# A change to a kernel

A Trainium2 kernel in raw Bass. Each change is traced through the code before it is run; then its result is given, and at the end why.

## The inputs

From the reference program:

~~~python
kernel_name = 'mk_adj_resnorm_d2_adj_r2_e01957'
_drawn_inputs = setup_inputs
def setup_inputs(seed: int=0):
    np.random.seed(seed)
    _w = jnp.asarray
    def _rec_inputs():
        import jax
        import jax.numpy as jnp
        _gk = jax.random.key(seed)
        x = -0.0002928 + 1 * jax.random.normal(jax.random.fold_in(_gk, 1), (2048, 512), jnp.float32)
        _a = jax.random.bernoulli(jax.random.fold_in(_gk, 2), 0.000976562, (2048, 2048))
        _a = jnp.logical_or(_a, jnp.swapaxes(_a, -1, -2))
        _a = jnp.logical_or(_a, jnp.eye(2048, dtype=bool))
        _af = _a.astype(jnp.float32)
        adj = _af
        return (x, adj)
    x, adj = _rec_inputs()
    def _L0_gnn_setup():
        import jax, jax.numpy as jnp
        import numpy as np
        N = 2048
        D_IN = 512
        H = 16
        DH = D_IN // H
        ALPHA = 0.2
        MASK_VAL = -65500.0
        key = jax.random.key(seed)
        ks = jax.random.split(key, 7)
        x = jax.random.normal(ks[0], (N, D_IN), dtype=jnp.float32)
        adj = jax.random.randint(ks[1], (N, N), 0, 2).astype(jnp.float32)
        s = 1.0 / np.sqrt(D_IN)
        W_seq = jax.random.normal(ks[2], (D_IN, D_IN), dtype=jnp.float32) * s
        a1 = jax.random.normal(ks[3], (DH,), dtype=jnp.float32) / np.sqrt(DH)
        a2 = jax.random.normal(ks[4], (DH,), dtype=jnp.float32) / np.sqrt(DH)
        W_out = jax.random.normal(ks[5], (D_IN, D_IN), dtype=jnp.float32) * s
        b_out = jax.random.normal(ks[6], (D_IN,), dtype=jnp.float32) * 0.01
        return {'x': x, 'adj': adj, 'W_seq': W_seq, 'a1': a1, 'a2': a2, 'W_out': W_out, 'b_out': b_out}
    _L0_gnn_all = _L0_gnn_setup()
    _L0_gnn_in = {k: v for k, v in _L0_gnn_all.items() if k in ('W_seq', 'a1', 'a2', 'W_out', 'b_out')}
    del _L0_gnn_all
    def _L1_gnn_setup():
        import jax, jax.numpy as jnp
        import numpy as np
        N = 4096
        IN_FEATURES = 512
        OUT_FEATURES = 512
        key = jax.random.key(seed)
        k_x, k_adj, k_w, k_b = jax.random.split(key, 4)
        x = jax.random.normal(k_x, (N, IN_FEATURES), dtype=jnp.float32)
        adj = jax.random.uniform(k_adj, (N, N), dtype=jnp.float32)
        stdv = 1.0 / np.sqrt(OUT_FEATURES)
        weight = jax.random.uniform(k_w, (IN_FEATURES, OUT_FEATURES), dtype=jnp.float32, minval=-stdv, maxval=stdv)
        bias = jax.random.uniform(k_b, (OUT_FEATURES,), dtype=jnp.float32, minval=-stdv, maxval=stdv)
        return {'x': x, 'adj': adj, 'weight': weight, 'bias': bias}
    _L1_gnn_all = _L1_gnn_setup()
    _L1_gnn_in = {k: v for k, v in _L1_gnn_all.items() if k in ('weight', 'bias')}
    del _L1_gnn_all
    return {'x': x, 'adj': adj, 'L0_gnn_W_seq': _L0_gnn_in['W_seq'], 'L0_gnn_a1': _L0_gnn_in['a1'], 'L0_gnn_a2': _L0_gnn_in['a2'], 'L0_gnn_W_out': _L0_gnn_in['W_out'], 'L0_gnn_b_out': _L0_gnn_in['b_out'], 'L1_gnn_weight': _L1_gnn_in['weight'], 'L1_gnn_bias': _L1_gnn_in['bias']}
def setup_inputs(seed=0):
    import zlib
    import numpy as np
    out = dict(_drawn_inputs(seed))
    spreads = {}
    factors = {'L0_gnn_b_out': 3.896, 'L1_gnn_bias': 3.878}
    for name, (base, spread) in spreads.items():
        noise = np.random.default_rng([zlib.crc32(name.encode()), seed]).standard_normal(out[name].shape)
        drawn = base * np.exp(spread * noise) if base else spread * noise
        out[name] = jnp.asarray(drawn.astype(out[name].dtype))
    for name, factor in factors.items():
        out[name] = (out[name] * factor).astype(out[name].dtype)
    return out
~~~

## The kernel

This version passes the check below. Parts that the changes do not touch are left out, as marked.

~~~python
import concourse.bass as bass
from concourse import mybir
from contextlib import ExitStack
P = 128
N = 2048
D = 512
H = 16
DH = D // H
T = N // P
KC = D // P
HALVES = 2
TH = T // HALVES
NH = N // HALVES
C = DH + 1
CV = 2 * C
CW = 2 * CV
PAIRS = H // 2
CH = 4
NCH = T // CH
BANK = 512
TB = BANK // CW
AG = [(0, 6), (6, 11), (11, 16)]
SLOPE = 0.2
STEEP = 2.0 ** 40
UP = 64.0
FP8_ONE = 56
EPS = 1e-5
fp32, fp16, bf16 = mybir.dt.float32, mybir.dt.float16, mybir.dt.bfloat16
fp8, u8, u32 = mybir.dt.float8e4, mybir.dt.uint8, mybir.dt.uint32
ALU = mybir.AluOpType
ACT = mybir.ActivationFunctionType
AX = mybir.AxisListType
def spread(ap, shape):
    return ap.to_broadcast(shape)
def project_nodes(nc, x, adj, w, a1, a2, s1_rows, adjT, hid, V, AB, S2):
    ctx = ExitStack()
    with ctx:
        def sb(name, shape, dt):
            return ctx.enter_context(nc.sbuf_tensor(name, shape, dt))
        def pb(name, shape, dt):
            return ctx.enter_context(nc.psum_tensor(name, shape, dt))
        def sem(name):
            return ctx.enter_context(nc.semaphore(name))
        WX = D + 2 * H
        at = sb("at", [P, 2, N], fp32)
        XB = N // D
        xt = at[:].rearrange("p u (q d) -> p (u q) d", q=XB)
        ab = sb("ab", [P, 2, N], bf16)
        parts = hid[:].rearrange("p t h c -> p (t h c)").bitcast(fp16)[:, 0:2 * T * D].rearrange(
            "p (w t k n) -> p w t k n", w=2, t=T, k=KC)
        xh, xl = parts[:, 0], parts[:, 1]
        wf = sb("wf", [P, KC, WX], fp32)
        wp = sb("wp", [P, H, DH], fp32)
        wh = sb("wh", [P, KC, WX], fp16)
        wl = sb("wl", [P, KC, WX], fp16)
        av = sb("av", [P, 2, DH], fp32)
        sc = sb("sc", [P, T, 2, H], fp32)
        srow = ab[0:2 * H, :, :].rearrange("p u n -> p (u n)").bitcast(fp32)
        gmx = sb("gmx", [2 * H, 1], fp32)
        grow = sb("grow", [1, 2 * H], fp32)
        ones = sb("ones", [1, P], fp32)
        G = sb("G", [P, 2 * H], fp32)
# ... lines 63 to 65 left out
        F = sb("F", [P, 2, T, H], fp32)
        vt = wf[:].rearrange("p k n -> p (k n)")[:, 0:2 * H * CV].rearrange("p (u h a c) -> p u h a c", u=2, h=H, a=2)
        idf = sb("idf", [P, P], fp32)
        idb = sb("idb", [P, P], bf16)
        pxt = [pb(f"pxt{u}", [P, KC, P], fp32) for u in range(2)]
        psq = [pb(f"psq{u}", [P, D], fp32) for u in range(2)]
        psc = [pb(f"psc{u}", [P, 2 * H], fp32) for u in range(2)]
        pat = [pb(f"pat{u}", [P, TH, P], bf16) for u in range(2)]
        rows = [psq[0][0:2 * H, :], psq[1][0:2 * H, :],
                pxt[0][0:2 * H].rearrange("h a b -> h (a b)"), pxt[1][0:2 * H].rearrange("h a b -> h (a b)")]
        w_loaded = sem("w_loaded")
        a_loaded = sem("a_loaded")
        x_loaded = [sem(f"x_loaded{u}") for u in range(2)]
        adj_loaded = [sem(f"adj_loaded{u}") for u in range(2)]
        ones_set = sem("ones_set")
        ident_ready = sem("ident_ready")
        w_prod = sem("w_prod")
        w_step = sem("w_step")
        w_high = sem("w_high")
        w_split = sem("w_split")
        x_turned = sem("x_turned")
        x_high = sem("x_high")
        x_split = sem("x_split")
        scored = sem("scored")
        score_out = sem("score_out")
        score_turned = sem("score_turned")
        row_out = sem("row_out")
        row_max = sem("row_max")
        max_turned = sem("max_turned")
        max_row = sem("max_row")
        max_spread = sem("max_spread")
        g_ready = sem("g_ready")
        row_stored = sem("row_stored")
# ... lines 99 to 101 left out
        cast_low = sem("cast_low")
        cast_high = sem("cast_high")
        adj_turned = sem("adj_turned")
        adj_out = sem("adj_out")
        projected = sem("projected")
        scaled = sem("scaled")
        v_high = sem("v_high")
        v_split = sem("v_split")
        pool_passed = sem("pool_passed_a")
        BODY = 2 * XB
        block = ctx.enter_context(nc.Block())
        @block.sync
        def _(sp):
            sp.dma_start(wf[:, :, 0:D], w.rearrange("(k p) n -> p k n", p=P)).then_inc(w_loaded, 16)
            sp.dma_start(av[:, 0, :], a1[None, :].to_broadcast([P, DH])).then_inc(a_loaded, 16)
            sp.dma_start(av[:, 1, :], a2[None, :].to_broadcast([P, DH])).then_inc(a_loaded, 16)
            for b in range(T // XB):
                u = b % 2
                if b >= 2:
                    sp.wait_ge(x_turned, XB * (b - 1))
                sp.dma_start(xt[:, u * XB:(u + 1) * XB, :],
                             x[b * XB:(b + 1) * XB, :, :].rearrange("q p d -> p q d")).then_inc(x_loaded[u], 16)
            def load(t, u, first):
                if first:
                    sp.wait_ge(x_turned, T - XB * (1 - u))
                else:
                    sp.wait_ge(cast_low, t - 1)
                    sp.wait_ge(cast_high, t - 1)
                sp.dma_start(at[:, u, :], adj[t, :, :]).then_inc(adj_loaded[u], 16)
            for u in range(2):
                load(u, u, True)
            with sp.Fori(1, T // 2) as i:
                for u in range(2):
                    load(2 * i + u, u, False)
            sp.wait_ge(row_stored, 16)
        @block.gpsimd
        def _(pool):
            nc.gpsimd.memset(idf[:], 1.0).then_inc(ones_set, 1)
            nc.gpsimd.memset(idb[:], 1.0).then_inc(ones_set, 1)
            nc.gpsimd.memset(ones[:], 1.0).then_inc(ones_set, 1)
            pool.wait_ge(ones_set, 3)
            for m in (idf, idb):
                nc.gpsimd.affine_select(out=m[:], in_=m[:], compare_op=ALU.is_equal, fill=0.0, base=0,
                                        pattern=[[-1, P]], channel_multiplier=1).then_inc(ident_ready, 1)
            pool.wait_ge(row_out, 4)
            pool.wait_ge(row_max, 1)
            pool.wait_ge(row_stored, 16)
            def cast(t, u, i, first):
                pool.wait_ge(adj_loaded[u], 16 * i + 16)
                if not first:
                    pool.wait_ge(adj_turned, 2 * t - 2).then_inc(pool_passed, 1)
                nc.gpsimd.tensor_copy(ab[:, u, NH:N], at[:, u, NH:N]).then_inc(cast_high, 1)
            for u in range(2):
                cast(u, u, 0, True)
            with pool.Fori(1, T // 2) as i:
                for u in range(2):
                    cast(2 * i + u, u, i, False)
        @block.scalar
        def _(act):
            act.wait_ge(w_step, 2 * KC)
            nc.scalar.activation(wh[:], wf[:], ACT.Copy, scale=UP).then_inc(w_high, 1)
            with act.Fori(0, T // BODY) as i:
                for v in range(BODY):
                    t = BODY * i + v
                    act.wait_ge(x_turned, t + 1)
                    nc.scalar.activation(xh[:, t], pxt[v % 2][:], ACT.Copy).then_inc(x_high, 1)
            for b in range(4):
                act.wait_ge(score_turned, b + 1)
                nc.scalar.activation(srow[:, b * BANK:(b + 1) * BANK], rows[b], ACT.Copy).then_inc(row_out, 1)
            act.wait_ge(row_out, 4)
            act.dma_start(s1_rows[:, :], srow[0:H, :]).then_inc(row_stored, 16)
            act.wait_ge(exp_in, 1)
            nc.scalar.activation(F[:, 0], tt[:], ACT.Exp).then_inc(exp_out, 1)
            nc.scalar.activation(F[:, 1], tt[:], ACT.Exp, scale=SLOPE).then_inc(exp_out, 1)
            act.wait_ge(e_step, 4)
            nc.scalar.activation(ea[:], ea[:], ACT.Exp).then_inc(exp_out, 1)
            with act.Fori(0, T // 2) as i:
                for u in range(2):
                    t = 2 * i + u
                    act.wait_ge(scaled, 2 * t + 2)
                    nc.scalar.activation(V[:, :, t, 0:CV], vt[:, u].rearrange("p h a c -> p h (a c)"),
                                         ACT.Copy).then_inc(v_high, 1)
                    for f in range(2):
                        act.wait_ge(adj_turned, 2 * t + f + 1)
                        nc.scalar.activation(adjT[:, t, f * TH:(f + 1) * TH, :], pat[f][:], ACT.Copy,
                                             scale=float(FP8_ONE)).then_inc(adj_out, 1)
        @block.vector
        def _(dve):
            nc.vector.memset(G[:, 0:1], 0.0).then_inc(x_split, 2)
            nc.vector.memset(G[:, 1:2], 0.0).then_inc(score_out, 2)
            dve.wait_ge(w_loaded, 16)
            dve.wait_ge(a_loaded, 32)
            for k in range(KC):
                for s in range(2):
                    if k or s:
                        dve.wait_ge(w_step, 2 * k + s)
                    nc.vector.tensor_tensor(wp[:], wf[:, k, 0:D].rearrange("p (h d) -> p h d", h=H),
                                            spread(av[:, s:s + 1, :], [P, H, DH]), ALU.mult).then_inc(w_prod, 1)
                    dve.wait_ge(w_prod, 2 * k + s + 1)
                    nc.vector.tensor_reduce(wf[:, k, D + s * H:D + (s + 1) * H], wp[:], AX.X,
                                            ALU.add).then_inc(w_step, 1)
            dve.wait_ge(w_high, 1)
            nc.vector.scalar_tensor_tensor(wl[:], wf[:], UP, wh[:], ALU.mult, ALU.subtract).then_inc(w_split, 1)
            with dve.Fori(0, T // BODY) as i:
                for v in range(BODY):
                    t = BODY * i + v
                    dve.wait_ge(x_high, t + 1)
                    nc.vector.tensor_tensor(xl[:, t], pxt[v % 2][:], xh[:, t], ALU.subtract).then_inc(x_split, 1)
                for v in range(BODY):
                    t = BODY * i + v
                    dve.wait_ge(scored, t + 1)
                    nc.vector.tensor_scalar(sc[:, t].rearrange("p s h -> p (s h)"), psc[v % 2][:], 1.0 / UP, None,
                                            ALU.mult).then_inc(score_out, 1)
            dve.wait_ge(row_out, 4)
            nc.vector.tensor_reduce(gmx[:], srow, AX.X, ALU.max).then_inc(row_max, 1)
            dve.wait_ge(max_turned, 1)
            nc.vector.tensor_copy(grow[:], psc[0][0:1, :]).then_inc(max_row, 1)
            dve.wait_ge(score_out, 2 + T)
            nc.vector.tensor_scalar(S2[:, :, 0, :], sc[:, :, 1, :].rearrange("p t h -> p h t"), -1.0, None, ALU.mult)
            nc.vector.tensor_scalar(S2[:, :, 1, :], sc[:, :, 1, :].rearrange("p t h -> p h t"), STEEP, None, ALU.mult)
            dve.wait_ge(max_spread, 1)
            nc.vector.tensor_copy(G[:], psc[1][:]).then_inc(g_ready, 1)
            dve.wait_ge(g_ready, 1)
            g = spread(G[:, None, H:2 * H], [P, T, H])
            nc.vector.tensor_tensor(tt[:], sc[:, :, 1, :], g, ALU.subtract).then_inc(exp_in, 1)
            dve.wait_ge(exp_out, 2)
            nc.vector.tensor_tensor(tt[:], sc[:, :, 0, :], g, ALU.add).then_inc(e_step, 1)
            dve.wait_ge(e_step, 1)
            nc.vector.scalar_tensor_tensor(lr[:], tt[:], SLOPE, tt[:], ALU.mult, ALU.max).then_inc(e_step, 1)
            dve.wait_ge(e_step, 2)
            nc.vector.tensor_tensor(ea[:, 0], tt[:], lr[:], ALU.subtract).then_inc(e_step, 1)
            nc.vector.scalar_tensor_tensor(ea[:, 1], tt[:], SLOPE, lr[:], ALU.mult, ALU.subtract).then_inc(e_step, 1)
            dve.wait_ge(row_stored, 16)
            def low(t, u):
                dve.wait_ge(v_high, t + 1)
                nc.vector.tensor_tensor(V[:, :, t, CV:CW], vt[:, u].rearrange("p h a c -> p h (a c)"),
                                        V[:, :, t, 0:CV], ALU.subtract).then_inc(v_split, 1)
            def slot(t, u, i, first, second):
                dve.wait_ge(adj_loaded[u], 16 * i + 16)
                if not first and not second:
                    dve.wait_ge(adj_turned, 2 * t - 2)
                nc.vector.tensor_copy(ab[:, u, 0:NH], at[:, u, 0:NH]).then_inc(cast_low, 1)
                if not first:
                    low(t - 1, 1 - u)
                dve.wait_ge(projected, t + 1)
                if not first and not second:
                    dve.wait_ge(v_split, t - 1)
                nc.vector.tensor_tensor(vt[:, u, :, :, 0:DH],
                                        spread(psq[u][:].rearrange("p (h d) -> p h d", h=H)[:, :, None, :],
                                               [P, H, 2, DH]),
                                        spread(F[:, :, t, :].rearrange("p a h -> p h a")[:, :, :, None],
                                               [P, H, 2, DH]), ALU.mult).then_inc(scaled, 1)
                nc.vector.tensor_scalar(vt[:, u, :, :, DH], F[:, :, t, :].rearrange("p a h -> p h a"), UP, None,
                                        ALU.mult).then_inc(scaled, 1)
            slot(0, 0, 0, True, False)
            slot(1, 1, 0, False, True)
            dve.wait_ge(exp_out, 3)
            nc.vector.tensor_copy(AB[:, :, 0, :], ea[:, 0])
            nc.vector.tensor_scalar(AB[:, :, 1, :], ea[:, 1], -1.0, None, ALU.mult)
            with dve.Fori(1, T // 2) as i:
                for u in range(2):
                    slot(2 * i + u, u, i, False, False)
            low(T - 1, 1)
        @block.tensor
        def _(pe):
            PARTS = ((xh, wh), (xh, wl), (xl, wh))
            pe.wait_ge(ident_ready, 2)
            with pe.Fori(0, T // BODY) as i:
                for v in range(BODY):
                    t = BODY * i + v
                    if v % XB == 0:
                        pe.wait_ge(x_loaded[v // XB], 16 * i + 16)
                    pe.wait_ge(x_split, t + 1)
                    for k in range(KC):
                        last = nc.tensor.transpose(pxt[v % 2][:, k, :], xt[:, v, k * P:(k + 1) * P], idf[:])
                    last.then_inc(x_turned, 1)
                pe.wait_ge(w_split, 1)
                for v in range(BODY):
                    t = BODY * i + v
                    pe.wait_ge(x_split, t + 3)
                    pe.wait_ge(score_out, t + 1)
                    for k in range(KC):
                        for m, (lhs, rhs) in enumerate(PARTS):
                            last = nc.tensor.matmul(psc[v % 2][:], lhs[:, t, k, :], rhs[:, k, D:WX],
                                                    start=(k == 0 and m == 0), stop=(k == KC - 1 and m == 2))
                    last.then_inc(scored, 1)
            for t in range(T):
                pe.wait_ge(score_out, t + 3)
                ins = nc.tensor.transpose(rows[t // 4][:, (t % 4) * P:(t % 4 + 1) * P],
                                          sc[:, t].rearrange("p s h -> p (s h)"), idf[:])
                if t % 4 == 3:
                    ins.then_inc(score_turned, 1)
            pe.wait_ge(row_max, 1)
            nc.tensor.transpose(psc[0][0:1, :], gmx[:], idf[0:2 * H, 0:2 * H]).then_inc(max_turned, 1)
            pe.wait_ge(max_row, 1)
            nc.tensor.matmul(psc[1][:], ones[:], grow[:], start=True, stop=True).then_inc(max_spread, 1)
            def slot(t, u, first, very_first):
                if not first:
                    pe.wait_ge(scaled, 2 * t - 2)
                for k in range(KC):
                    for m, (lhs, rhs) in enumerate(PARTS):
                        last = nc.tensor.matmul(psq[u][:], lhs[:, t, k, :], rhs[:, k, 0:D],
                                                start=(k == 0 and m == 0), stop=(k == KC - 1 and m == 2))
                last.then_inc(projected, 1)
                pe.wait_ge(cast_low, t + 1)
                pe.wait_ge(cast_high, t + 1)
                for f in range(2):
                    if not very_first:
                        pe.wait_ge(adj_out, 2 * t + f - 1)
                    for b in range(TH):
                        c = (f * TH + b) * P
                        last = nc.tensor.transpose(pat[f][:, b, :], ab[:, u, c:c + P], idb[:])
                    last.then_inc(adj_turned, 1)
            slot(0, 0, True, True)
            slot(1, 1, True, False)
            with pe.Fori(1, T // 2) as i:
                for u in range(2):
                    slot(2 * i + u, u, False, False)
def attend(nc, s1_rows, adjT, V, AB, S2, hid):
    ctx = ExitStack()
    with ctx:
        def sb(name, shape, dt):
            return ctx.enter_context(nc.sbuf_tensor(name, shape, dt))
        def pb(name, shape, dt):
            return ctx.enter_context(nc.psum_tensor(name, shape, dt))
        def sem(name):
            return ctx.enter_context(nc.semaphore(name))
# ... lines 329 to 356 left out
        ITER = HALVES * PAIRS
# ... lines 358 to 360 left out
        def _(sp):
            def load(it, half, p, first):
                for a in range(2):
                    g = 2 * it + a
                    if not first:
                        sp.wait_ge(masked, NCH * (g - 1))
                    sp.dma_start(s1b[a][:], s1_rows[bass.ds(2 * p + a, 1), bass.ds(half * NH, NH)]
                                 .to_broadcast([P, NH])).then_inc(head_in[a], 16)
                    sp.dma_start(s2c[a][:], S2[:, 2 * p + a, :, :]).then_inc(head_in[a], 16)
                    if not first:
                        sp.wait_ge(head_done, g - 1)
                    sp.dma_start(vcur[a][:], V[:, 2 * p + a, :, :]).then_inc(v_in[a], 16)
                    if a == 0:
                        if not first:
                            sp.wait_ge(plain_done, 3 * it)
                        sp.dma_start(tile[:], adjT[:, it, :, :]).then_inc(tile_in, 16)
            load(0, 0, 0, True)
            with sp.Fori(1, PAIRS) as p:
                load(p, 0, p, False)
            with sp.Fori(0, PAIRS) as p:
                load(p + PAIRS, 1, p, False)
        @block.scalar
        def _(act):
            def evict(g, a, first):
                act.wait_ge(head_done, g + 1)
                if not first:
                    act.wait_ge(joined, g)
                nc.scalar.activation(esum[a][:, 0:2 * TB, :].rearrange("p (b t) c -> p b (t c)", b=2),
                                     pe_e[a][:, 0:2, 0:TB * CW], ACT.Copy).then_inc(head_out, 1)
                nc.scalar.activation(esum[a][:, 2 * TB:TH, :].rearrange("p t c -> p (t c)"),
                                     pe_e[a][:, 2, 0:(TH - 2 * TB) * CW], ACT.Copy).then_inc(head_out, 1)
            def slots(it, first):
                for a in range(2):
                    g = 2 * it + a
                    act.wait_ge(head_in[a], 32 * it + 32)
                    if not first:
                        act.wait_ge(head_done, g - 1).then_inc(act_passed, 1)
                    for c in range(NCH):
                        for j in range(CH * c + CH // 2, CH * (c + 1)):
                            ins = nc.scalar.activation(edge[a][:, j, :].bitcast(fp8), s1b[a][:], ACT.Sigmoid,
                                                       bias=s2c[a][:, 1, j:j + 1], scale=STEEP, saturate=False)
                        ins.then_inc(act_sign, 1)
                    if not (first and a == 0):
                        evict(g - 1, 1 - a, first)
            slots(0, True)
            with act.Fori(1, ITER) as it:
                slots(it, False)
            evict(2 * ITER - 1, 1, False)
        @block.vector
        def _(dve):
            def evict_plain(n, k):
                h0, h1 = AG[k]
                dve.wait_ge(plain_done, n + 1)
                nc.vector.tensor_copy(asum[:, h0:h1, :].rearrange("p h c -> p (h c)"),
                                      pe_a[k % 2][:, 0:(h1 - h0) * CV]).then_inc(plain_out, 1)
            def slots(it, half, first):
                for a in range(2):
                    g = 2 * it + a
                    dve.wait_ge(head_in[a], 32 * it + 32)
                    if not first:
                        dve.wait_ge(head_done, g - 1)
                    def sign(c):
                        for j in range(CH * c, CH * c + CH // 2):
                            ins = nc.vector.tensor_scalar(edge[a][:, j, :], s1b[a][:], s2c[a][:, 0, j:j + 1],
                                                          float(FP8_ONE), ALU.is_gt, ALU.mult)
                        ins.then_inc(dve_sign, 1)
                    sign(0)
                    for c in range(NCH):
                        if c + 1 < NCH:
                            sign(c + 1)
                        dve.wait_ge(act_sign, NCH * g + c + 1)
                        dve.wait_ge(dve_sign, NCH * g + c + 1)
                        e = edge[a][:, CH * c:CH * (c + 1), :].rearrange("p j (t i) -> p j t i", t=TH).bitcast(u32)
                        m = adjT[:, half * TH:(half + 1) * TH, CH * c:CH * (c + 1), :].rearrange(
                            "p t j i -> p j t i").bitcast(u32)
                        nc.vector.tensor_tensor(e, e, m, ALU.bitwise_and).then_inc(masked, 1)
                    if a == 1:
                        if not first:
                            dve.wait_ge(joined_a, it)
                        evict_plain(3 * it, 0)
                    elif not first:
                        evict_plain(3 * it - 2, 1)
                        evict_plain(3 * it - 1, 2)
            slots(0, 0, True)
            with dve.Fori(1, PAIRS) as p:
                slots(p, 0, False)
            with dve.Fori(0, PAIRS) as p:
                slots(p + PAIRS, 1, False)
            evict_plain(3 * ITER - 2, 1)
            evict_plain(3 * ITER - 1, 2)
        @block.tensor
        def _(pe):
            def plain_sum(it, k, first):
                h0, h1 = AG[k]
                if k == 2 or not first:
                    pe.wait_ge(plain_out, 3 * it + (0, -1, 1)[k]).then_inc(pe_passed, 1)
                if k == 0:
                    pe.wait_ge(tile_in, 16 * it + 16).then_inc(pe_passed, 1)
                for j in range(T):
                    ins = nc.tensor.matmul(pe_a[k % 2][:, 0:(h1 - h0) * CV], tile[:, j, :].bitcast(fp8),
                                           V[:, h0:h1, j, :].rearrange("p h (w c) -> p h w c", w=2)[:, :, :, C:CV],
                                           start=(j == 0), stop=(j == T - 1))
                ins.then_inc(plain_done, 1)
            def slots(it, first):
                for a in range(2):
                    g = 2 * it + a
                    pe.wait_ge(v_in[a], 16 * it + 16)
                    if not first:
                        pe.wait_ge(head_out, 2 * g - 2)
                    for c in range(NCH):
                        pe.wait_ge(masked, NCH * g + c + 1).then_inc(pe_passed, 1)
                        for j in range(CH * c, CH * (c + 1)):
                            for i in range(TH):
                                b, o = i // TB, (i % TB) * CW
                                ins = nc.tensor.matmul(pe_e[a][:, b, o:o + CW],
                                                       edge[a][:, j, i * P:(i + 1) * P].bitcast(fp8), vcur[a][:, j, :],
                                                       start=(j == 0 and i % TB == 0), stop=(j == T - 1),
                                                       skip_group_check=True)
                    ins.then_inc(head_done, 1)
                    for k in ((0,), (1, 2))[a]:
                        plain_sum(it, k, first)
            slots(0, True)
            with pe.Fori(1, ITER) as it:
                slots(it, False)
        @block.gpsimd
        def _(pool):
            nc.gpsimd.memset(hid[:], 0.0).then_inc(joined, 1)
            pool.wait_ge(joined, 1)
            def join(g, half, h, a):
                pool.wait_ge(head_out, 2 * g + 2)
                nc.gpsimd.tensor_tensor(pair[:].rearrange("p t s c -> p t (s c)"), esum[a][:, :, 0:CV],
                                        esum[a][:, :, CV:CW], ALU.add).then_inc(joined, 1)
                pool.wait_ge(joined, g + 2).then_inc(pool_passed, 1)
                nc.gpsimd.tensor_tensor(pair[:], pair[:],
                                        spread(AB[:, half * TH:(half + 1) * TH, :, bass.ds(h, 1)],
                                               [P, TH, 2, C]), ALU.mult).then_inc(p_step, 1)
                for s in range(2):
                    pool.wait_ge(p_step, 3 * g + s + 1).then_inc(pool_passed, 1)
                    nc.gpsimd.tensor_tensor(hid[:, half * TH:(half + 1) * TH, h, :],
                                            hid[:, half * TH:(half + 1) * TH, h, :], pair[:, :, s, :],
                                            ALU.add).then_inc(p_step, 1)
                pool.wait_ge(p_step, 3 * g + 3)
            def join_plain(t):
                pool.wait_ge(plain_out, 3 * t + 3)
                nc.gpsimd.tensor_tensor(plain[:], asum[:, :, 0:C], asum[:, :, C:CV], ALU.add).then_inc(joined_a, 1)
                pool.wait_ge(joined_a, t + 1).then_inc(pool_passed, 1)
                nc.gpsimd.tensor_tensor(plain[:], plain[:], spread(AB[:, t, 1, :][:, :, None], [P, H, C]),
                                        ALU.mult).then_inc(q_step, 1)
                pool.wait_ge(q_step, 2 * t + 1).then_inc(pool_passed, 1)
                nc.gpsimd.tensor_tensor(hid[:, t], hid[:, t], plain[:], ALU.subtract).then_inc(q_step, 1)
                pool.wait_ge(q_step, 2 * t + 2)
            join(0, 0, 0, 0)
            with pool.Fori(1, PAIRS) as p:
                join(2 * p - 1, 0, 2 * p - 1, 1)
                join_plain(p - 1)
                join(2 * p, 0, 2 * p, 0)
            join(H - 1, 0, H - 1, 1)
            join_plain(PAIRS - 1)
            join(H, 1, 0, 0)
            with pool.Fori(1, PAIRS) as p:
                join(H + 2 * p - 1, 1, 2 * p - 1, 1)
                join_plain(PAIRS + p - 1)
                join(H + 2 * p, 1, 2 * p, 0)
            join(2 * H - 1, 1, H - 1, 1)
            join_plain(T - 1)
def finish(nc, x, w_out, b_out, w1, b1, out, adjT, hid):
    ctx = ExitStack()
    with ctx:
        def sb(name, shape, dt):
            return ctx.enter_context(nc.sbuf_tensor(name, shape, dt))
        def pb(name, shape, dt):
            return ctx.enter_context(nc.psum_tensor(name, shape, dt))
        def sem(name):
            return ctx.enter_context(nc.semaphore(name))
        wf = [sb(f"wf{m}", [P, KC, D], fp32) for m in range(2)]
# ... lines 536 to 538 left out
        idf = sb("idf2", [P, P], fp32)
        xr = sb("xr", [P, 2, D], fp32)
# ... lines 541 to 565 left out
        w_split = sem("w_split2")
# ... lines 567 to 593 left out
        stored = [sem(f"stored{u}") for u in range(2)]
        def over_tiles(eng, slot, ahead=None):
            for u in range(2):
                slot(u, u, 0, True)
# ... lines 598 to 611 left out
        def _(sp):
            for m, src in enumerate((w_out, w1)):
                sp.dma_start(wf[m][:], src.rearrange("(k p) n -> p k n", p=P)).then_inc(w_in, 16)
            for m, src in enumerate((b_out, b1)):
                sp.dma_start(bias[:, m, :], src[None, :].to_broadcast([P, D])).then_inc(b_in, 16)
            def load(t, u, i, first):
                if not first:
                    sp.wait_ge(z_ready, t - 1)
                sp.dma_start(xr[:, u, :], x[t, :, :]).then_inc(x_in[u], 16)
            over_tiles(sp, load)
            def edges(t, u, i, first):
                if not first:
                    sp.wait_ge(gathered, t - 1)
                sp.dma_start(tile[u][:], adjT[:, t, :, :]).then_inc(tile_in[u], 16)
            over_tiles(sp, edges)
# ... lines 627 to 635 left out
            def normalise(t, u):
                nc.gpsimd.tensor_tensor(ht[:, u, :].rearrange("p (h d) -> p h d", h=H), hid[:, t, :, 0:DH],
                                        spread(rec[:, t, :][:, :, None], [P, H, DH]), ALU.mult).then_inc(hid_ready, 1)
# ... lines 639 to 651 left out
            def slot(t, u, i, first):
                pool.wait_ge(turned, t + 1)
                normalise(t + 2, u)
                residual(t, u, i, first)
# ... lines 656 to 706 left out
            def s_out(t, u, i, first):
                act.wait_ge(mixed, T + t + 1)
                nc.scalar.activation(sh[:, t, :], pm[u][:], ACT.Copy).then_inc(s_high, 1)
# ... lines 710 to 717 left out
            def store(t, u, i, first):
                act.wait_ge(o_ready, t + 1)
                act.dma_start(out[t, :, :], y[:, u]).then_inc(stored[u], 16)
# ... lines 721 to 731 left out
            def low(n, t, u):
                dve.wait_ge(t_high, n + t + 1)
                nc.vector.tensor_tensor(tl[:, u], pt[u][:], th[:, u], ALU.subtract).then_inc(t_split, 1)
# ... lines 735 to 754 left out
            def slot(t, u, first, final):
                if not final:
                    low(0, t + 1, 1 - u)
                biased(t, u, first)
                if not (first and t == 0):
                    elu(t - 1, 1 - u)
                if not first:
                    if not (isinstance(t, int) and t == 2):
                        norm(0, t - 3, 1 - u, x1[:, t - 3, :], x1_ready)
                    stats(0, t - 2, u)
# ... lines 765 to 778 left out
            def s_low(t, u):
                dve.wait_ge(s_high, t + 1)
                nc.vector.tensor_tensor(sl[:, t, :], pm[u][:], sh[:, t, :], ALU.subtract).then_inc(s_split, 1)
# ... lines 782 to 868 left out
def gat_gcn(nc, x, adj, w_seq, a1, a2, w_out, b_out, w1, b1, out):
    s1_rows = nc.dram_tensor("s1_rows", [H, N], fp32, kind="Internal").ap()
# ... lines 871 to 873 left out
    with ExitStack() as ctx:
        adjT = ctx.enter_context(nc.sbuf_tensor("adjT", [P, T, T, P], u8))
        hid = ctx.enter_context(nc.sbuf_tensor("hid", [P, T, H, C], fp32))
        with ExitStack() as mid:
            AB = mid.enter_context(nc.sbuf_tensor("AB", [P, T, 2, H], fp32))
            S2 = mid.enter_context(nc.sbuf_tensor("S2", [P, H, 2, T], fp32))
            V = mid.enter_context(nc.sbuf_tensor("V", [P, H, T, CW], fp16))
# ... lines 881 to 883 left out
_INS = ['x', 'adj', 'L0_gnn_W_seq', 'L0_gnn_a1', 'L0_gnn_a2', 'L0_gnn_W_out', 'L0_gnn_b_out',
        'L1_gnn_weight', 'L1_gnn_bias']
_OUTS = [((2048, 512), 'float32')]
def kernel(**inputs):
# ... lines 888 to 893 left out
    for name in _INS:
        a = _np.ascontiguousarray(inputs[name])
        arrays[f"in_{name}_dram"] = a
        args.append(nc.dram_tensor(f"in_{name}_dram", a.shape, _mybir.dt.from_np(a.dtype), kind="ExternalInput").ap())
    for i, (shape, dtype) in enumerate(_OUTS):
        dt = _mybir.dt.from_np(_np.dtype(dtype))
        args.append(nc.dram_tensor(f"out_{i}_dram", shape, dt, kind="ExternalOutput").ap())
# ... lines 901 to 904 left out
~~~

## The check

Each version is built for the chip and then run in the instruction-level simulator with its race detector on. The run must end, and the outputs must be finite and agree with the reference within bounds. A version can fail by a data race, a semaphore race, a deadlock, NaN or inf, wrong values, a read of memory that it has not written, or a refusal by the build. The simulator fills memory that was never written with NaN and refuses most reads of bytes that still belong to an earlier tile.

## Change 1, to the kernel above

~~~diff
--- before.py
+++ after.py
@@ -45,17 +45,19 @@
         at = sb("at", [P, 2, N], fp32)
         XB = N // D
         xt = at[:].rearrange("p u (q d) -> p (u q) d", q=XB)
-        ab = sb("ab", [P, 2, N], bf16)
+        ab = sb("ab", [P, 2, N], fp16)
         parts = hid[:].rearrange("p t h c -> p (t h c)").bitcast(fp16)[:, 0:2 * T * D].rearrange(
             "p (w t k n) -> p w t k n", w=2, t=T, k=KC)
         xh, xl = parts[:, 0], parts[:, 1]
         wf = sb("wf", [P, KC, WX], fp32)
-        wp = sb("wp", [P, H, DH], fp32)
+        wp = sb("wp", [P, 2, H, DH], fp32)
         wh = sb("wh", [P, KC, WX], fp16)
         wl = sb("wl", [P, KC, WX], fp16)
         av = sb("av", [P, 2, DH], fp32)
         sc = sb("sc", [P, T, 2, H], fp32)
-        srow = ab[0:2 * H, :, :].rearrange("p u n -> p (u n)").bitcast(fp32)
+        Vf = V[:].rearrange("p h t c -> p (h t c)")
+        xr = Vf[:, 0:4 * N].rearrange("p (u w q d) -> p u w q d", u=2, w=2, q=XB)
+        srow = Vf[0:2 * H, 4 * N:6 * N].bitcast(fp32)
         gmx = sb("gmx", [2 * H, 1], fp32)
         grow = sb("grow", [1, 2 * H], fp32)
         ones = sb("ones", [1, P], fp32)
@@ -66,13 +68,13 @@
         F = sb("F", [P, 2, T, H], fp32)
         vt = wf[:].rearrange("p k n -> p (k n)")[:, 0:2 * H * CV].rearrange("p (u h a c) -> p u h a c", u=2, h=H, a=2)
         idf = sb("idf", [P, P], fp32)
-        idb = sb("idb", [P, P], bf16)
-        pxt = [pb(f"pxt{u}", [P, KC, P], fp32) for u in range(2)]
+        idb = sb("idb", [P, P], fp16)
+        pxt = [pb(f"pxt{u}", [P, 2, KC, P], fp16) for u in range(2)]
         psq = [pb(f"psq{u}", [P, D], fp32) for u in range(2)]
         psc = [pb(f"psc{u}", [P, 2 * H], fp32) for u in range(2)]
-        pat = [pb(f"pat{u}", [P, TH, P], bf16) for u in range(2)]
+        pat = [pb(f"pat{u}", [P, TH, P], fp16) for u in range(2)]
         rows = [psq[0][0:2 * H, :], psq[1][0:2 * H, :],
-                pxt[0][0:2 * H].rearrange("h a b -> h (a b)"), pxt[1][0:2 * H].rearrange("h a b -> h (a b)")]
+                *(p[0:2 * H].rearrange("h w a b -> h (w a b)").bitcast(fp32) for p in pxt)]
         w_loaded = sem("w_loaded")
         a_loaded = sem("a_loaded")
         x_loaded = [sem(f"x_loaded{u}") for u in range(2)]
@@ -84,8 +86,10 @@
         w_high = sem("w_high")
         w_split = sem("w_split")
         x_turned = sem("x_turned")
-        x_high = sem("x_high")
+        x_cast = sem("x_cast")
         x_split = sem("x_split")
+        even_out = sem("even_out")
+        odd_out = sem("odd_out")
         scored = sem("scored")
         score_out = sem("score_out")
         score_turned = sem("score_turned")
@@ -112,18 +116,19 @@
         block = ctx.enter_context(nc.Block())
         @block.sync
         def _(sp):
-            sp.dma_start(wf[:, :, 0:D], w.rearrange("(k p) n -> p k n", p=P)).then_inc(w_loaded, 16)
             sp.dma_start(av[:, 0, :], a1[None, :].to_broadcast([P, DH])).then_inc(a_loaded, 16)
             sp.dma_start(av[:, 1, :], a2[None, :].to_broadcast([P, DH])).then_inc(a_loaded, 16)
             for b in range(T // XB):
                 u = b % 2
+                if b == 2:
+                    sp.dma_start(wf[:, :, 0:D], w.rearrange("(k p) n -> p k n", p=P)).then_inc(w_loaded, 16)
                 if b >= 2:
-                    sp.wait_ge(x_turned, XB * (b - 1))
+                    sp.wait_ge(x_split, b - 1)
                 sp.dma_start(xt[:, u * XB:(u + 1) * XB, :],
                              x[b * XB:(b + 1) * XB, :, :].rearrange("q p d -> p q d")).then_inc(x_loaded[u], 16)
             def load(t, u, first):
                 if first:
-                    sp.wait_ge(x_turned, T - XB * (1 - u))
+                    sp.wait_ge(x_split, T // XB - 1 + u)
                 else:
                     sp.wait_ge(cast_low, t - 1)
                     sp.wait_ge(cast_high, t - 1)
@@ -143,9 +148,14 @@
             for m in (idf, idb):
                 nc.gpsimd.affine_select(out=m[:], in_=m[:], compare_op=ALU.is_equal, fill=0.0, base=0,
                                         pattern=[[-1, P]], channel_multiplier=1).then_inc(ident_ready, 1)
-            pool.wait_ge(row_out, 4)
-            pool.wait_ge(row_max, 1)
-            pool.wait_ge(row_stored, 16)
+            pool.wait_ge(w_loaded, 16)
+            pool.wait_ge(a_loaded, 32)
+            for k in range(KC):
+                for s in range(2):
+                    if k:
+                        pool.wait_ge(w_step, 2 * k + s - 1)
+                    nc.gpsimd.tensor_tensor(wp[:, s], wf[:, k, 0:D].rearrange("p (h d) -> p h d", h=H),
+                                            spread(av[:, s:s + 1, :], [P, H, DH]), ALU.mult).then_inc(w_prod, 1)
             def cast(t, u, i, first):
                 pool.wait_ge(adj_loaded[u], 16 * i + 16)
                 if not first:
@@ -158,13 +168,22 @@
                     cast(2 * i + u, u, i, False)
         @block.scalar
         def _(act):
+            def cut(b):
+                act.wait_ge(x_loaded[b % 2], 16 * (b // 2 + 1))
+                if b >= 2:
+                    act.wait_ge(x_turned, XB * (b - 1))
+                nc.scalar.activation(xr[:, b % 2, 0], xt[:, b % 2 * XB:(b % 2 + 1) * XB, :],
+                                     ACT.Copy).then_inc(x_cast, 1)
+            cut(0)
+            cut(1)
+            for t in range(0, T, 2):
+                act.wait_ge(x_turned, t + 1)
+                nc.scalar.activation(parts[:, :, t].rearrange("p w k n -> p w (k n)"),
+                                     pxt[0][:].rearrange("p w k n -> p w (k n)"), ACT.Copy).then_inc(even_out, 1)
+                if t % XB == XB - 2 and t // XB + 2 < T // XB:
+                    cut(t // XB + 2)
             act.wait_ge(w_step, 2 * KC)
             nc.scalar.activation(wh[:], wf[:], ACT.Copy, scale=UP).then_inc(w_high, 1)
-            with act.Fori(0, T // BODY) as i:
-                for v in range(BODY):
-                    t = BODY * i + v
-                    act.wait_ge(x_turned, t + 1)
-                    nc.scalar.activation(xh[:, t], pxt[v % 2][:], ACT.Copy).then_inc(x_high, 1)
             for b in range(4):
                 act.wait_ge(score_turned, b + 1)
                 nc.scalar.activation(srow[:, b * BANK:(b + 1) * BANK], rows[b], ACT.Copy).then_inc(row_out, 1)
@@ -175,43 +194,54 @@
             nc.scalar.activation(F[:, 1], tt[:], ACT.Exp, scale=SLOPE).then_inc(exp_out, 1)
             act.wait_ge(e_step, 4)
             nc.scalar.activation(ea[:], ea[:], ACT.Exp).then_inc(exp_out, 1)
+            act.wait_ge(row_stored, 16)
             with act.Fori(0, T // 2) as i:
                 for u in range(2):
                     t = 2 * i + u
-                    act.wait_ge(scaled, 2 * t + 2)
-                    nc.scalar.activation(V[:, :, t, 0:CV], vt[:, u].rearrange("p h a c -> p h (a c)"),
-                                         ACT.Copy).then_inc(v_high, 1)
                     for f in range(2):
                         act.wait_ge(adj_turned, 2 * t + f + 1)
                         nc.scalar.activation(adjT[:, t, f * TH:(f + 1) * TH, :], pat[f][:], ACT.Copy,
                                              scale=float(FP8_ONE)).then_inc(adj_out, 1)
+                    act.wait_ge(scaled, 2 * t + 2)
+                    nc.scalar.activation(V[:, :, t, 0:CV], vt[:, u].rearrange("p h a c -> p h (a c)"),
+                                         ACT.Copy).then_inc(v_high, 1)
         @block.vector
         def _(dve):
-            nc.vector.memset(G[:, 0:1], 0.0).then_inc(x_split, 2)
-            nc.vector.memset(G[:, 1:2], 0.0).then_inc(score_out, 2)
-            dve.wait_ge(w_loaded, 16)
-            dve.wait_ge(a_loaded, 32)
+            for n, (free, banks) in enumerate(((even_out, 1), (odd_out, 1), (score_out, 2))):
+                nc.vector.memset(G[:, n:n + 1], 0.0).then_inc(free, banks)
+            def cut(b):
+                dve.wait_ge(x_cast, b + 1)
+                if b >= 2:
+                    dve.wait_ge(x_turned, XB * (b - 1))
+                nc.vector.tensor_tensor(xr[:, b % 2, 1], xt[:, b % 2 * XB:(b % 2 + 1) * XB, :], xr[:, b % 2, 0],
+                                        ALU.subtract).then_inc(x_split, 1)
+            cut(0)
+            cut(1)
+            for t in range(1, T, 2):
+                dve.wait_ge(x_turned, t + 1)
+                nc.vector.tensor_copy(parts[:, :, t], pxt[1][:]).then_inc(odd_out, 1)
+                if t % XB == XB - 1 and t // XB + 2 < T // XB:
+                    cut(t // XB + 2)
             for k in range(KC):
                 for s in range(2):
-                    if k or s:
-                        dve.wait_ge(w_step, 2 * k + s)
-                    nc.vector.tensor_tensor(wp[:], wf[:, k, 0:D].rearrange("p (h d) -> p h d", h=H),
-                                            spread(av[:, s:s + 1, :], [P, H, DH]), ALU.mult).then_inc(w_prod, 1)
                     dve.wait_ge(w_prod, 2 * k + s + 1)
-                    nc.vector.tensor_reduce(wf[:, k, D + s * H:D + (s + 1) * H], wp[:], AX.X,
+                    nc.vector.tensor_reduce(wf[:, k, D + s * H:D + (s + 1) * H], wp[:, s], AX.X,
                                             ALU.add).then_inc(w_step, 1)
             dve.wait_ge(w_high, 1)
             nc.vector.scalar_tensor_tensor(wl[:], wf[:], UP, wh[:], ALU.mult, ALU.subtract).then_inc(w_split, 1)
-            with dve.Fori(0, T // BODY) as i:
-                for v in range(BODY):
-                    t = BODY * i + v
-                    dve.wait_ge(x_high, t + 1)
-                    nc.vector.tensor_tensor(xl[:, t], pxt[v % 2][:], xh[:, t], ALU.subtract).then_inc(x_split, 1)
-                for v in range(BODY):
-                    t = BODY * i + v
+            with dve.Fori(0, T // 2) as i:
+                for u in range(2):
+                    t = 2 * i + u
                     dve.wait_ge(scored, t + 1)
-                    nc.vector.tensor_scalar(sc[:, t].rearrange("p s h -> p (s h)"), psc[v % 2][:], 1.0 / UP, None,
+                    nc.vector.tensor_scalar(sc[:, t].rearrange("p s h -> p (s h)"), psc[u][:], 1.0 / UP, None,
                                             ALU.mult).then_inc(score_out, 1)
+            def cast(t, u, i, first):
+                dve.wait_ge(adj_loaded[u], 16 * i + 16)
+                if not first:
+                    dve.wait_ge(adj_turned, 2 * t - 2)
+                nc.vector.tensor_copy(ab[:, u, 0:NH], at[:, u, 0:NH]).then_inc(cast_low, 1)
+            cast(0, 0, 0, True)
+            cast(1, 1, 0, True)
             dve.wait_ge(row_out, 4)
             nc.vector.tensor_reduce(gmx[:], srow, AX.X, ALU.max).then_inc(row_max, 1)
             dve.wait_ge(max_turned, 1)
@@ -231,20 +261,13 @@
             dve.wait_ge(e_step, 2)
             nc.vector.tensor_tensor(ea[:, 0], tt[:], lr[:], ALU.subtract).then_inc(e_step, 1)
             nc.vector.scalar_tensor_tensor(ea[:, 1], tt[:], SLOPE, lr[:], ALU.mult, ALU.subtract).then_inc(e_step, 1)
-            dve.wait_ge(row_stored, 16)
             def low(t, u):
                 dve.wait_ge(v_high, t + 1)
                 nc.vector.tensor_tensor(V[:, :, t, CV:CW], vt[:, u].rearrange("p h a c -> p h (a c)"),
                                         V[:, :, t, 0:CV], ALU.subtract).then_inc(v_split, 1)
-            def slot(t, u, i, first, second):
-                dve.wait_ge(adj_loaded[u], 16 * i + 16)
-                if not first and not second:
-                    dve.wait_ge(adj_turned, 2 * t - 2)
-                nc.vector.tensor_copy(ab[:, u, 0:NH], at[:, u, 0:NH]).then_inc(cast_low, 1)
-                if not first:
-                    low(t - 1, 1 - u)
+            def weigh(t, u, first):
                 dve.wait_ge(projected, t + 1)
-                if not first and not second:
+                if not first:
                     dve.wait_ge(v_split, t - 1)
                 nc.vector.tensor_tensor(vt[:, u, :, :, 0:DH],
                                         spread(psq[u][:].rearrange("p (h d) -> p h d", h=H)[:, :, None, :],
@@ -253,14 +276,17 @@
                                                [P, H, 2, DH]), ALU.mult).then_inc(scaled, 1)
                 nc.vector.tensor_scalar(vt[:, u, :, :, DH], F[:, :, t, :].rearrange("p a h -> p h a"), UP, None,
                                         ALU.mult).then_inc(scaled, 1)
-            slot(0, 0, 0, True, False)
-            slot(1, 1, 0, False, True)
+            weigh(0, 0, True)
+            weigh(1, 1, True)
+            low(0, 0)
             dve.wait_ge(exp_out, 3)
             nc.vector.tensor_copy(AB[:, :, 0, :], ea[:, 0])
             nc.vector.tensor_scalar(AB[:, :, 1, :], ea[:, 1], -1.0, None, ALU.mult)
             with dve.Fori(1, T // 2) as i:
                 for u in range(2):
-                    slot(2 * i + u, u, i, False, False)
+                    cast(2 * i + u, u, i, False)
+                    weigh(2 * i + u, u, False)
+                    low(2 * i + u - 1, 1 - u)
             low(T - 1, 1)
         @block.tensor
         def _(pe):
@@ -270,19 +296,23 @@
                 for v in range(BODY):
                     t = BODY * i + v
                     if v % XB == 0:
-                        pe.wait_ge(x_loaded[v // XB], 16 * i + 16)
-                    pe.wait_ge(x_split, t + 1)
-                    for k in range(KC):
-                        last = nc.tensor.transpose(pxt[v % 2][:, k, :], xt[:, v, k * P:(k + 1) * P], idf[:])
+                        pe.wait_ge(x_split, 2 * i + v // XB + 1)
+                    pe.wait_ge((even_out, odd_out)[v % 2], XB * i + v // 2 + 1)
+                    for w in range(2):
+                        for k in range(KC):
+                            last = nc.tensor.transpose(pxt[v % 2][:, w, k, :],
+                                                       xr[:, v // XB, w, v % XB, k * P:(k + 1) * P], idb[:])
                     last.then_inc(x_turned, 1)
-                pe.wait_ge(w_split, 1)
-                for v in range(BODY):
-                    t = BODY * i + v
-                    pe.wait_ge(x_split, t + 3)
+            pe.wait_ge(even_out, 1 + T // 2)
+            pe.wait_ge(odd_out, 1 + T // 2)
+            pe.wait_ge(w_split, 1)
+            with pe.Fori(0, T // 2) as i:
+                for u in range(2):
+                    t = 2 * i + u
                     pe.wait_ge(score_out, t + 1)
                     for k in range(KC):
                         for m, (lhs, rhs) in enumerate(PARTS):
-                            last = nc.tensor.matmul(psc[v % 2][:], lhs[:, t, k, :], rhs[:, k, D:WX],
+                            last = nc.tensor.matmul(psc[u][:], lhs[:, t, k, :], rhs[:, k, D:WX],
                                                     start=(k == 0 and m == 0), stop=(k == KC - 1 and m == 2))
                     last.then_inc(scored, 1)
             for t in range(T):
@@ -291,11 +321,7 @@
                                           sc[:, t].rearrange("p s h -> p (s h)"), idf[:])
                 if t % 4 == 3:
                     ins.then_inc(score_turned, 1)
-            pe.wait_ge(row_max, 1)
-            nc.tensor.transpose(psc[0][0:1, :], gmx[:], idf[0:2 * H, 0:2 * H]).then_inc(max_turned, 1)
-            pe.wait_ge(max_row, 1)
-            nc.tensor.matmul(psc[1][:], ones[:], grow[:], start=True, stop=True).then_inc(max_spread, 1)
-            def slot(t, u, first, very_first):
+            def project(t, u, first):
                 if not first:
                     pe.wait_ge(scaled, 2 * t - 2)
                 for k in range(KC):
@@ -303,6 +329,7 @@
                         last = nc.tensor.matmul(psq[u][:], lhs[:, t, k, :], rhs[:, k, 0:D],
                                                 start=(k == 0 and m == 0), stop=(k == KC - 1 and m == 2))
                 last.then_inc(projected, 1)
+            def turn_edges(t, u, very_first):
                 pe.wait_ge(cast_low, t + 1)
                 pe.wait_ge(cast_high, t + 1)
                 for f in range(2):
@@ -312,11 +339,19 @@
                         c = (f * TH + b) * P
                         last = nc.tensor.transpose(pat[f][:, b, :], ab[:, u, c:c + P], idb[:])
                     last.then_inc(adj_turned, 1)
-            slot(0, 0, True, True)
-            slot(1, 1, True, False)
+            turn_edges(0, 0, True)
+            pe.wait_ge(row_max, 1)
+            nc.tensor.transpose(psc[0][0:1, :], gmx[:], idf[0:2 * H, 0:2 * H]).then_inc(max_turned, 1)
+            pe.wait_ge(row_out, 4)
+            project(0, 0, True)
+            pe.wait_ge(max_row, 1)
+            nc.tensor.matmul(psc[1][:], ones[:], grow[:], start=True, stop=True).then_inc(max_spread, 1)
+            turn_edges(1, 1, False)
+            project(1, 1, True)
             with pe.Fori(1, T // 2) as i:
                 for u in range(2):
-                    slot(2 * i + u, u, False, False)
+                    turn_edges(2 * i + u, u, False)
+                    project(2 * i + u, u, False)
 def attend(nc, s1_rows, adjT, V, AB, S2, hid):
     ctx = ExitStack()
     with ctx:
@@ -464,6 +499,8 @@
             def slots(it, first):
                 for a in range(2):
                     g = 2 * it + a
+                    for k in ((0,), (1, 2))[a]:
+                        plain_sum(it, k, first)
                     pe.wait_ge(v_in[a], 16 * it + 16)
                     if not first:
                         pe.wait_ge(head_out, 2 * g - 2)
@@ -477,8 +514,6 @@
                                                        start=(j == 0 and i % TB == 0), stop=(j == T - 1),
                                                        skip_group_check=True)
                     ins.then_inc(head_done, 1)
-                    for k in ((0,), (1, 2))[a]:
-                        plain_sum(it, k, first)
             slots(0, True)
             with pe.Fori(1, ITER) as it:
                 slots(it, False)
~~~

### Trace

1. The hunks, in order.
   - `ab`, `idb` and `pat` become fp16. `wp` becomes [P,2,H,DH]. `xr` and `srow` become views of V. `pxt` becomes [P,2,KC,P] fp16, and `rows[2:4]` are bitcasts of it.
   - Semaphores: `x_high` goes; `x_cast`, `even_out` and `odd_out` arrive; `x_split` is redefined.
   - sync: the `wf` load moves, and loads wait on `x_split`.
   - gpsimd: the `wp` products arrive and three row waits go.
   - scalar: `cut`, even-tile copies, a `row_stored` wait, and adjT copies ahead of V copies.
   - vector: `cut`, odd-tile copies, `cast`, `weigh` and `low` reordered.
   - tensor: fp16 transposes, a separate score loop, `turn_edges` and `project`.
   - `attend`: `plain_sum` moves ahead of the head matmuls.

2. Shapes and space. V holds 16·16·132 = 33792 fp16 per partition. `xr` takes 0:8192 = 2·2·4·512. `srow` takes 8192:12288, which is 2048 fp32, on 32 partitions. The two are disjoint and inside V. `pxt[u]` is 2·4·128·2 = 2048 bytes, one bank as before, and its bitcast gives 512 fp32 columns. `pat` keeps 2048 bytes. SBUF grows by 2 KiB in `wp`. The visible total is about 190 KiB against about 208, and unseen `tt`, `lr` and `ea` have small uses.

3. Operand legality. Both transpose inputs and outputs are fp16, and the Trainium skill's PSUM page says a transpose writes the input dtype uncast, in pairs of slots. Each output run has 128 elements at an even start, so every pair is aligned. The Pool product reads and writes SBUF only. Adjacency values 0 and 1 are exact in fp16.

4. Can an x block be overwritten early in `xt`? The load for b=2 waits `x_split` 1. `x_split` comes from vector `cut(0)`, which waited `x_cast` 1, so both readers are finished. b=3 waits 2. Adjacency u=0 waits 4-1+0 = 3 (block 2 consumed), u=1 waits 4. Each half is covered.

5. Can `xr` be overwritten early? `cut(2)` on both engines waits `x_turned` 4, so tiles 0..3 have been transposed. ACT overwrites plane 0, which DVE read in its `cut(0)`. PE reached `x_turned` 4 only after `x_split` 1, so that read is over. `cut(3)` waits 8, after `x_split` 2. PE's wait `2*i + v // XB + 1` gives 1, 2, 3, 4, matching the blocks.

6. Do the `pxt` counts meet? Memsets give `even_out` and `odd_out` 1 each. PE t=0 and t=1 wait 1; t=2 waits 2 (after ACT t=0); t=3 waits `odd_out` 2 (after DVE t=1); t=8 waits 4+0+1 = 5 = 1+4; t=15 waits 4+3+1 = 8, one initial plus tiles 1..13 odd, seven. Afterwards PE waits 9 on both, so all `parts` are written before the scores and `pxt` is free for `rows`.

7. Could this front deadlock? ACT after t=2 runs `cut(2)`, needing `x_turned` 4. PE t=3 needs only DVE's t=1 copy. PE t=8 needs `x_split` 3, from DVE after its t=3 copy and `x_cast` 3. The x reload for b=2 needs only `x_split` 1. It progresses.

8. Who covers the waits removed with the old product code? Pool waits `w_loaded` 16 and `a_loaded` 32, both DMAs on `av` included. `wp[:, s]` is reused after `w_step` 2k+s-1: for k=1,s=0 that is 1, exactly the reduce of (0,0); for k=3,s=1 it is 6, the reduce of (2,1). DVE waits `w_prod` 2k+s+1. ACT reads `wf` after `w_step` 8, which orders the load and all products through DVE. `w_split` follows `w_high`. Later `vt` writes over `wf` come after every reader.

9. Score loop. PE t waits `score_out` t+1 with 2 given at first: t=0 needs 1, t=2 needs 3, one eviction of `psc[0]`. The last row transpose waits 18 = 2+16, so both `psc` banks are free for the maximum.

10. Do the removed row waits on Pool and DVE expose `ab`? `srow` no longer lies there, so early casts touch nothing live. Their inputs wait on `adj_loaded`. `ab` for t is rewritten after `adj_turned` 2t-2: t=2 needs 2, both halves of tile 0.

11. Does a V write destroy `srow` or `xr`? ACT waits `row_stored` 16 before its loop, so the DMA's read has landed. DVE's maximum read precedes `row_max`, which PE waits before `max_turned`, which DVE waits before `scaled`; ACT's V write waits `scaled` 2. The last `xr` read is covered by DVE's wait for `x_turned` 16 on the same chain. DVE's low half follows `v_high`.

12. Does `project(0, 0, True)` overwrite `psq[0]` under ACT's row copy? `pe.wait_ge(row_out, 4)` stands directly before it, and also covers `psq[1]`.

13. Startup order. PE: edges 0, `max_turned`, project 0, `max_spread`, edges 1 (waits `adj_out` 1, 2), project 1. ACT reaches `adj_out` after the exps, which need DVE's chain up to `max_spread`, already issued. ACT emits `adj_out` 1, 2 before `scaled` 2, so it depends on nothing later. DVE `weigh(0)` needs `projected` 1, `weigh(1)` needs 2, then `low(0)` needs `v_high` 1. No cycle.

14. Steady loop, t=2: DVE casts (`adj_turned` 2), PE turns (`cast_low` 3, `adj_out` 3, 4 from ACT t=1), then projects after `scaled` 2. `weigh(2)` waits `v_split` 1, given by `low(0)`. Then `low(1)` needs `v_high` 2, after `scaled` 4. At t=3, `weigh(3)` waits `v_split` 2, already given. At t=15, `weigh` waits 14, given by `low(13)` at t=14; `low(14)` follows and `low(15, 1)` ends it. ACT reading `vt[u]` precedes `v_high`, hence `v_split`.

15. `attend`, first trip: `plain_sum(0,0)` waits only `tile_in` 16. At a=1, k=2 waits `plain_out` 1, from DVE after masking head 1. Those masks need ACT's signs for head 1, which ACT issues before its eviction, and no result from PE's head 1. So PE can stall there without blocking its supplier.

16. Middle trip, it=5: k=0 waits `plain_out` 15. DVE evicts sums 13 and 14 after masking head 10; its entry needs `head_done` 9, already done. The tile load needs `head_done` 9 and `plain_done` 15, both behind PE. At a=1, k=2 waits 16; DVE's eviction needs `joined_a` 5, and Pool's `join_plain(4)` needs `plain_out` 15 and head 9's eviction, which ACT makes at the end of its a=0 slot. For it=15 the counts scale the same way, and the trailing evictions take 46 and 47. `pe_a[0]` and `pe_a[1]` are rewritten only after their evictions.

17. Weighing. The riskiest access is V as scratch for `srow` under later V writes; `act.wait_ge(row_stored, 16)` and the `row_max` to `scaled` chain close it. The moved `plain_sum` adds waits, yet its supplier never needs the delayed head. The left-out lines, those that declare `tt`, `lr` and `ea` among them, cannot be checked. No fault is found, so a pass is forecast.

Verdict before the run: it passes the check (chance of passing: 87 in 100).

### Result

The version passed the check.

## Why change 1 passed

A near version failed with a data race:

~~~text
PsumBankConflict: PSUM bank conflict (core 0): Activation READ(pxt0) and the earlier DVE READ(pxt0) both use PSUM bank 0, partitions 0-31, and nothing orders them: the earlier instruction is DVE instruction #6 and engine Activation is only synchronized with DVE instructions through #4.
Prior Instruction I-281 : DVE TensorCopy wait:S[x_turned]>=1 out=[dt.float16@hid_set+8192:[[16896, 128], [1, 512]]] in=[dt.float16@pxt0_set+512:[[1024, 128], [1, 512]]]  update:S[low_out]++1
[cut]
~~~

From that version to this one (the hunks that bear on the fault; one other is left out):

~~~diff
--- before.py
+++ after.py
@@ -177,8 +177,9 @@
             cut(0)
             cut(1)
-            for t in range(T):
+            for t in range(0, T, 2):
                 act.wait_ge(x_turned, t + 1)
-                nc.scalar.activation(xh[:, t], pxt[t % 2][:, 0], ACT.Copy).then_inc(high_out, 1)
-                if t % XB == XB - 1 and t // XB + 2 < T // XB:
+                nc.scalar.activation(parts[:, :, t].rearrange("p w k n -> p w (k n)"),
+                                     pxt[0][:].rearrange("p w k n -> p w (k n)"), ACT.Copy).then_inc(even_out, 1)
+                if t % XB == XB - 2 and t // XB + 2 < T // XB:
                     cut(t // XB + 2)
             act.wait_ge(w_step, 2 * KC)
@@ -207,6 +208,6 @@
         @block.vector
         def _(dve):
-            for n, free in enumerate((high_out, low_out, score_out)):
-                nc.vector.memset(G[:, n:n + 1], 0.0).then_inc(free, 2)
+            for n, (free, banks) in enumerate(((even_out, 1), (odd_out, 1), (score_out, 2))):
+                nc.vector.memset(G[:, n:n + 1], 0.0).then_inc(free, banks)
             def cut(b):
                 dve.wait_ge(x_cast, b + 1)
@@ -217,7 +218,7 @@
             cut(0)
             cut(1)
-            for t in range(T):
+            for t in range(1, T, 2):
                 dve.wait_ge(x_turned, t + 1)
-                nc.vector.tensor_copy(xl[:, t], pxt[t % 2][:, 1]).then_inc(low_out, 1)
+                nc.vector.tensor_copy(parts[:, :, t], pxt[1][:]).then_inc(odd_out, 1)
                 if t % XB == XB - 1 and t // XB + 2 < T // XB:
                     cut(t // XB + 2)
@@ -297,6 +298,5 @@
                     if v % XB == 0:
                         pe.wait_ge(x_split, 2 * i + v // XB + 1)
-                    pe.wait_ge(high_out, t + 1)
-                    pe.wait_ge(low_out, t + 1)
+                    pe.wait_ge((even_out, odd_out)[v % 2], XB * i + v // 2 + 1)
                     for w in range(2):
                         for k in range(KC):
@@ -304,6 +304,6 @@
                                                        xr[:, v // XB, w, v % XB, k * P:(k + 1) * P], idb[:])
                     last.then_inc(x_turned, 1)
-            pe.wait_ge(high_out, 2 + T)
-            pe.wait_ge(low_out, 2 + T)
+            pe.wait_ge(even_out, 1 + T // 2)
+            pe.wait_ge(odd_out, 1 + T // 2)
             pe.wait_ge(w_split, 1)
             with pe.Fori(0, T // 2) as i:
~~~

The delicate place is the eviction of `pxt`. Each `pxt[u]` holds the high and low planes of a tile in one 2 KiB bank (2·4·128 fp16), so two engines reading different planes would still meet in that bank.

Here every even tile goes wholly through ACT, `pxt[0][:].rearrange("p w k n -> p w (k n)")`, and every odd tile wholly through DVE, `nc.vector.tensor_copy(parts[:, :, t], pxt[1][:])`. PE refills each bank only after its own reader, by `pe.wait_ge((even_out, odd_out)[v % 2], XB * i + v // 2 + 1)`. ACT reads `pxt[1]` later as a row, behind `pe.wait_ge(odd_out, 1 + T // 2)`.

The near version let ACT copy `pxt[t % 2][:, 0]` and DVE `pxt[t % 2][:, 1]`, both behind the same `x_turned`. The message names the DVE copy with `low_out` and an ACT read of `pxt0`, likely the `high_out` copy of tile 0. The planes differ, yet nothing orders the two reads. The rule stands in the message and in the Trainium skill's PSUM page: two engines must not access one bank and quadrant at once, reads included.

On a chip. No chip run of this version is shown, and a pass in the simulator leaves that open.

The trace in hindsight. The forecast was right. Step 6 comes nearest to the deciding place: its counts recount correctly (5 at t=8, 8 at t=15, 9 afterwards). It asks whether PE refills a bank too early and whether `pxt` is free for `rows`, though, and never whether ACT and DVE could read one `pxt` bank together, which is what broke the near version. The parity split that prevents this is named in step 1, as "even-tile copies" and "odd-tile copies", and used in the counts of step 6, but no step gives it as the protection against two readers of one bank. Step 17 names V as scratch for `srow` as the riskiest access; its closing waits hold. Step 2's space total rests partly on a guess about the unprinted `tt`, `lr` and `ea`; the clean build settles that. The clean simulator run also settles the deadlock doubts of steps 7, 13, 15 and 16 for that run.

To carry over. When two tensors are packed into one PSUM bank and two engines evict them, check the pair of readers as well as the writer's refill wait: reads of disjoint columns in the same bank and quadrant still need an order, or one engine per bank.
